# A change to a kernel

A Trainium2 kernel in raw Bass. Each change is traced through the code before it is run; then its result is given, and at the end why.

## The inputs

The reference program's inputs, by name, type and shape:

~~~text
x: float32 [16, 256, 256]
ctx_768: float32 [16, 120, 192]
L0_attn_in_proj_w: float32 [4, 768, 256]
L0_attn_in_proj_b: float32 [4, 768]
L0_attn_out_proj_w: float32 [4, 256, 256]
L0_attn_out_proj_b: float32 [4, 256]
L0_attn_ffn1_w: float32 [4, 1024, 256]
L0_attn_ffn1_b: float32 [4, 1024]
L0_attn_ffn2_w: float32 [4, 256, 1024]
L0_attn_ffn2_b: float32 [4, 256]
L0_attn_ln1_w: float32 [4, 256]
L0_attn_ln1_b: float32 [4, 256]
L0_attn_ln2_w: float32 [4, 256]
L0_attn_ln2_b: float32 [4, 256]
L0_attn_final_w: float32 [256]
L0_attn_final_b: float32 [256]
L0_xattn_Wq: float32 [256, 256]
L0_xattn_bq: float32 [256]
L0_xattn_Wk: float32 [192, 256]
L0_xattn_bk: float32 [256]
L0_xattn_Wv: float32 [192, 256]
L0_xattn_bv: float32 [256]
L0_xattn_W1: float32 [256, 512]
L0_xattn_b1: float32 [512]
L0_xattn_W2: float32 [512, 256]
L0_xattn_b2: float32 [256]
L0_ffn_W1: float32 [8, 256, 1024]
L0_ffn_b1: float32 [8, 1024]
L0_ffn_W2: float32 [8, 1024, 256]
L0_ffn_b2: float32 [8, 256]
L0_ffn_Wr: float32 [256, 8]
L0_ffn_br: float32 [8]
~~~

## The kernel

This version passes the check below. Parts that the changes do not touch are left out, as marked.

~~~python
from contextlib import ExitStack
import concourse.bass as bass
from concourse import mybir
ALU = mybir.AluOpType
ACT = mybir.ActivationFunctionType
AX = mybir.AxisListType
F32 = mybir.dt.float32
F16 = mybir.dt.float16
BF16 = mybir.dt.bfloat16
P = 128
D = 256
KD = D // P
# ... lines 13 to 15 left out
NG = N_TOK // GT
# ... lines 17 to 31 left out
    def __init__(self, sem, per, unit=1):
        self.sem, self.per, self.unit = sem, per, unit
    def credit(self):
        return self.per * self.unit
    def after(self, n, k=None):
        k = self.per if k is None else k
        return n * (self.per * self.unit) + (self.per + k) * self.unit
# ... lines 39 to 41 left out
    def __init__(self, sem, per, unit=1, spent=None):
        self.sem, self.start = (spent.sem, spent.after(L * NG - 1)) if spent else (sem, 0)
# ... lines 44 to 117 left out
class CrossStart:
    LAG = 5
    NORMS = 3
    SPLITS = ((0, 3 * KD * D), (3 * KD * D, 3 * KD * D + KD * F2), (3 * KD * D + KD * F2, 3 * KD * D + 2 * KD * F2 + KD * E))
    def __init__(self, sb, sem, shared, dram):
# ... lines 123 to 148 left out
        self.rooted = sig("rooted", n + 3 + 3 * NEWTON)
# ... lines 150 to 181 left out
    def joint_root(self, dve, n):
        stats, mean_var, var, square, slope, half, root, rooted = (
            self.stats, self.mean_var, self.var, self.square, self.slope, self.half, self.root, self.rooted)
        for i, g in enumerate((n, n - 1, n - self.LAG)):
# ... lines 186 to 188 left out
        for t in range(self.NORMS * TT):
            dve.bn_aggr(mean_var[:, t, :], stats[:, t, :]).then_inc(rooted.sem, 1)
        k = self.NORMS * TT
        dve.wait_ge(rooted.sem, rooted.after(n, k))
        dve.tensor_scalar(var[:, :], mean_var[:, :, 1], EPS, None, ALU.add).then_inc(rooted.sem, 1)
        dve.wait_ge(rooted.sem, rooted.after(n, k + 1))
        dve.tensor_scalar(half[:, :], var[:, :].bitcast(mybir.dt.int32), 1, None, ALU.logical_shift_right)\
           .then_inc(rooted.sem, 1)
        dve.wait_ge(rooted.sem, rooted.after(n, k + 2))
        dve.tensor_scalar(root[0][:, :].bitcast(mybir.dt.int32), half[:, :], -1.0, float(0x5F3759DF),
                          ALU.mult, ALU.add).then_inc(rooted.sem, 1)
        for i in range(NEWTON):
            k += 3
            y, new = root[i % 2], root[(i + 1) % 2]
            dve.wait_ge(rooted.sem, rooted.after(n, k))
            dve.tensor_tensor(square[:, :], y[:, :], y[:, :], ALU.mult).then_inc(rooted.sem, 1)
            dve.wait_ge(rooted.sem, rooted.after(n, k + 1))
            dve.scalar_tensor_tensor(slope[:, :], square[:, :], -0.5, var[:, :], ALU.mult, ALU.mult)\
               .then_inc(rooted.sem, 1)
            dve.wait_ge(rooted.sem, rooted.after(n, k + 2))
            dve.scalar_tensor_tensor(new[:, :], slope[:, :], 1.5, y[:, :], ALU.add, ALU.mult)\
               .then_inc(rooted.sem, 1)
    def scale_tiles(self, dve, i, n, src, out, done):
        rstd = self.root[NEWTON % 2]
        dve.wait_ge(self.rooted.sem, self.rooted.after(n))
# ... lines 214 to 240 left out
def decoder(nc, sb, sem, psum, shared, dram):
# ... lines 242 to 914 left out
    def _(dve):
        for s in (w_lo, qb_ready, ln1_steps, z1, xl1, mx_in, rd_in, on_in, ol, xo, ln2_steps, z2, xl2, y_x, h_l[1],
                  *start.stats_in, start.rooted, start.zf, start.z1):
# ... lines 918 to 1172 left out
def cross(nc, sb, sem, psum, shared, dram):
# ... lines 1174 to 1229 left out
    def has(n):
        return 0 <= n < NG
# ... lines 1232 to 1243 left out
        before = AT[stage, n, k] - R
# ... lines 1245 to 1693 left out
    def _(dve):
# ... lines 1695 to 1736 left out
        def last_scaled(n):
            start.scale_tiles(dve, 2, n + start.LAG, start.x_tiles(n), start.x_tiles(n), z2)
# ... lines 1739 to 1785 left out
        for n in BODIES:
# ... lines 1787 to 1827 left out
                outputs(n - 1, 3)
            if has(n):
                maxima(n, 2, 1)
            if has(n + 1):
                sum_low(n + 1, 1)
            if has(n - 1):
                outputs_low(n - 1, 0)
                outputs_low(n - 1, 1)
            if has(n):
                maxima(n, 3, 0)
            if has(n - 2):
                last_stats(n - 2)
            if has(n + 2) and n + 2 > 0:
                start.sum_stats(dve, n + 2)
            if has(n):
                maxima(n, 3, 1)
            if 1 < n + 3 < NG + start.LAG:
                start.joint_root(dve, n + 3)
            if has(n - 2):
                last_scaled(n - 2)
            if has(n + 2) and n + 2 > 0:
                sum_scaled(n + 2)
            if has(n + 1):
                maxima(n + 1, 0, 0)
            if n == 0:
                start.outputs_low(dve)
            if has(n - 3):
                router_weights(n - 3)
    @block.gpsimd
    def _(pool):
        for s in (ctx_l, qk_l, h_l, z1b):
            pool.sem_inc(s.sem, s.credit())
        pool.wait_ge(s_const, 16 * 3)
        def add_bias(n):
            pool.wait_ge(z1.sem, z1.after(n))
            pool.tensor_tensor(x[:, bass.ds(n * TT, TT), :], z[1][:, :, :], row["b2"].unsqueeze(1)
                               .to_broadcast([P, TT, D]), ALU.add).then_inc(z1b.sem, 1)
        def context_low(n):
            pool.wait_ge(ctx_h.sem, ctx_h.after(n))
            pool.tensor_tensor(ctx[n % 2][1][:, :, :], ctx32[:, :, :], ctx[n % 2][0][:, :, :], ALU.subtract)\
                .then_inc(ctx_l.sem, 1)
        def hidden_low(n, m):
            pool.wait_ge(h_h.sem, h_h.after(n, m + 1))
            pool.wait_ge(h_f.sem, h_f.after(n, m + 1))
            if m == 0:
                pool.wait_ge(Y_ps.sem, Y_ps.after(n - 1))
            pool.tensor_tensor(hT[1][:, m, :], h32[:, m, :], hT[0][:, m, :], ALU.subtract).then_inc(h_l.sem, 1)
        def first_pair_sum(p):
            if p == 5:
                pool.wait_ge(O_ps.sem, O_ps.after(NG - 1))
                pool.wait_ge(shared["first_x"], 16)
            wait(pool, x_sum, 0, X_SUM[p] - 1)
            if p == 6:
                wait(pool, x_lo[1], 0, 1)
            if p == 4:
                wait(pool, x_lo[0], 0, 2)
            pair_sum(pool, B, p).then_inc(x_sum.sem, 1)
        def first_pair_low(p):
            wait(pool, x_hi, 0, X_AT[p])
            pool.tensor_tensor(xB[1][:, p - 1, :], B[p], xB[0][:, p - 1, :], ALU.subtract)\
                .then_inc(x_lo[0 if p in X_LOW[0] else 1].sem, 1)
        def query_key_low(n, m):
            pool.wait_ge(qk_h.sem, qk_h.after(n, m + 1))
            pool.wait_ge(qk_f.sem, qk_f.after(n, m + 1))
            if m % 2 == 0:
                pool.wait_ge(heads_in[m // 2].sem, heads_in[m // 2].after(n - 1))
            width = GT if m % 2 == 0 else GB * S
            pool.tensor_tensor(QK[1][:, m, 0:width], qk32[:, m % 2, 0:width], QK[0][:, m, 0:width],
                               ALU.subtract).then_inc(qk_l.sem, 1)
        for n in BODIES:
            if has(n) and n > 1:
                start.add_first(pool, n, 0)
            if has(n) and n > 1:
                start.add_first(pool, n, 1)
                start.add_first(pool, n, 2)
            if n == NG + 2:
                first_pair_sum(5)
                first_pair_sum(7)
            if has(n - 3):
                hidden_low(n - 3, 0)
# ... lines 1908 to 1913 stand in the diff
                hidden_low(n - 3, 2)
                hidden_low(n - 3, 3)
            if n == NG + 2:
                for p in (3, 1, 2):
                    first_pair_low(p)
                first_pair_sum(6)
                first_pair_sum(4)
                for p in (5, 7, 6, 4):
                    first_pair_low(p)
            if has(n - 1):
                query_key_low(n - 1, 2)
                query_key_low(n - 1, 3)
            if has(n):
                context_low(n)
    block_ctx.close()
def expert_raw(shared, i):
    return shared["PR"][i].rearrange("p s n -> p (s n)")[:, 0:KD * F]
QUARTER = F // 2
assert QUARTER == GT
def blocks_of(at):
    return {(k, c): at[:, k, c * QUARTER:(c + 1) * QUARTER] for k in range(KD) for c in range(2)}
PRODUCTS = 7
def first_weight_blocks(shared):
    own = blocks_of(expert_raw(shared, 0).rearrange("p (k n) -> p k n", k=KD))
    s3 = shared["PR"][0].rearrange("p s n -> p (s n)")[:, KD * F:KD * F + QUARTER]
    return {1: own[0, 0], 2: own[1, 0], 4: own[1, 1], 5: own[0, 1], 6: own[0, 0], 3: own[1, 0], 7: s3}
def first_weight_sum(engine, A, p):
    out, a, b, op = {7: (A[7], A[1], A[5], ALU.subtract), 5: (A[5], A[5], A[4], ALU.add),
                     6: (A[6], A[5], A[1], ALU.subtract), 3: (A[3], A[2], A[6], ALU.subtract)}[p]
    return engine.tensor_tensor(out, a, b, op)
X_ORDER = (1, 2, 5, 3, 7, 6, 4)
X_AT = {p: i + 1 for i, p in enumerate(X_ORDER)}
X_SUM = {5: 1, 7: 2, 6: 3, 4: 4}
X_LOW = ((1, 2, 5), (3, 7, 6, 4))
def pair_blocks(shared):
    own = blocks_of(shared["stage"])
    t1 = shared["PR"][0].rearrange("p s n -> p (s n)")[:, KD * F + QUARTER:KD * F + 2 * QUARTER]
    return {1: own[0, 0], 2: own[1, 0], 3: own[1, 1], 5: t1, 7: own[0, 1], 6: own[1, 1], 4: own[1, 0]}
def pair_sum(engine, B, p):
    out, a, b = {5: (B[5], B[7], B[1]), 7: (B[7], B[3], B[7]), 6: (B[6], B[3], B[5]), 4: (B[4], B[2], B[6])}[p]
    return engine.tensor_tensor(out, a, b, ALU.subtract)
def first_pair_half(shared, h):
    at = shared["spare"][:, :].bitcast(F16)[:, h * PRODUCTS * GT:(h + 1) * PRODUCTS * GT]
    return at.rearrange("p (i n) -> p i n", i=PRODUCTS)
def expert_half(shared, h):
    at = (shared["QS"], shared["KS"])[h].rearrange("p j n -> p (j n)")[:, 0:PRODUCTS * QUARTER]
    return at.rearrange("p (i n) -> p i n", i=PRODUCTS)
def experts(nc, sb, sem, banks, shared, dram, out):
    x, weight, weight_ws = shared["x"], shared["expert_weight"], shared["expert_weight_ws"]
    HB, YB = banks[0:4], banks[4:8]
    NP, NI = NG // 2, KF // 2
    ROUNDS = E * NP * NI
    PT = 2 * TT
    w1 = [[expert_half(shared, h) for h in range(2)], [sb(f"e_w1_{h}", [P, PRODUCTS, QUARTER], F16) for h in range(2)]]
    w2_even = shared["VS16"].rearrange("p (h k n) -> p h k n", h=2, k=KF)
    w2 = [[w2_even[:, h] for h in range(2)], [sb(f"e_w2_{h}", [P, KF, D], F16) for h in range(2)]]
    w2_raw = expert_raw(shared, 1).rearrange("p (k n) -> p k n", k=KF)
    A = first_weight_blocks(shared)
    stage = shared["stage"]
    B = pair_blocks(shared)
    own_x = [sb(f"e_xB{h}", [P, NP - 1, PRODUCTS, GT], F16) for h in range(2)]
    xB = [[first_pair_half(shared, h), *(own_x[h][:, p] for p in range(NP - 1))] for h in range(2)]
    b1 = sb("e_b1", [P, E, KF], F32)
    b2 = [sb(f"e_b2_{i}", [P, 1, D], F32) for i in range(2)]
    PLACE = ((0, 0), (1, 1), (0, 1), (1, 0))
    h32 = [sb(f"e_h32_{i}", [P, 4, GT], F32) for i in range(2)]
    common = sb("e_common", [P, GT], F32)
    scaled = sb("e_scaled", [P, D], F32)
    hT = [[sb(f"e_hT{i}_{h}", [P, 2, 2 * GT], F16) for h in range(2)] for i in range(2)]
    z = stage.rearrange("p k (a d) -> p (k a) d", d=D)
    stats, mean_var = sb("e_stats", [P, PT, 6], F32), sb("e_mean_var", [P, PT, 2], F32)
    var, square, slope = (sb(f"e_{name}", [P, PT], F32) for name in ("var", "square", "slope"))
    half_bits = sb("e_half_bits", [P, PT], mybir.dt.int32)
    root = [sb(f"e_root{i}", [P, PT], F32) for i in range(2)]
    shift = sb("e_shift", [P, PT], F32)
    def count(name, per, unit=1, of=None):
        return Count(None if of else sem("e_" + name), per, unit, shared["spent"][of] if of else None)
    s_b1, b2_in = sem("e_b1_in"), [count(f"b2_in{i}", 1, 16) for i in range(2)]
    raw_in = [count(f"raw_in{i}", 1, 16) for i in range(2)]
    w_sum, w1_hi, w1_lo = count("w_sum", 4), count("w1_hi", PRODUCTS), count("w1_lo", PRODUCTS)
# ... lines 1994 to 2499 left out
~~~

## The check

Each version is built for the chip and then run in the instruction-level simulator with its race detector on. The run must end, and the outputs must be finite and agree with the reference within bounds. A version can fail by a data race, a semaphore race, a deadlock, NaN or inf, wrong values, a read of memory that it has not written, or a refusal by the build. The simulator fills memory that was never written with NaN and refuses most reads of bytes that still belong to an earlier tile. The race detector takes semaphore waits and drains, with what follows from them, as order. Queue order serves between TensorE's matmuls and transposes, except in the row-tile case below; on another engine it does not order a compute instruction's write after an earlier compute instruction's read, whatever the distance. It also counts as data races, when nothing orders them, two engines on one PSUM bank and 32-partition quadrant, reads included; two matmuls from different row tiles of one tiling mode into one bank and quadrant; and two Pool instructions in which different Q7 cores both read or both write the same 16 partitions, the cores being counted from each operand's start partition. A wait on an engine's compute instruction covers its earlier compute instructions. Most reads of SBUF or PSUM bytes last written under another tensor's name are refused, padding included.

## Change 1, to the kernel above

~~~diff
--- before.py
+++ after.py
@@ -1908,6 +1908,9 @@
             if has(n - 1):
                 query_key_low(n - 1, 0)
                 query_key_low(n - 1, 1)
+            if has(n - 1) and 1 < n + 3 < NG + start.LAG:
+                pool.wait_ge(start.rooted.sem, start.rooted.after(n + 3))
+            if has(n - 1):
                 add_bias(n - 1)
             if has(n - 3):
                 hidden_low(n - 3, 1)
~~~

### Trace

1. The diff has one hunk, in the Pool loop of `cross`. The old `if has(n - 1):` held `query_key_low(n - 1, 0)`, `query_key_low(n - 1, 1)` and `add_bias(n - 1)`. It is now split around `pool.wait_ge(start.rooted.sem, start.rooted.after(n + 3))`, guarded by `has(n - 1) and 1 < n + 3 < NG + start.LAG`. It touches the semaphore of `start.rooted` only; no buffer, PSUM bank, shape or data index changes.

2. Is any call lost in the split? `query_key_low(n - 1, 0)` and `(n - 1, 1)` stay above the wait. `add_bias(n - 1)` runs under an identical `has(n - 1)`. Pool's own order of data instructions is unchanged, and an extra wait adds order, never removes it. No new unordered access comes from this.

3. Is the threshold reachable in value? `sig("rooted", n + 3 + 3 * NEWTON)` sizes the signal, and `joint_root` increments once per `bn_aggr`, three times for var, half and the first root, then three times per Newton step. With `k = NORMS * TT`, that is k + 3 + 3 * NEWTON increments. `after(n)` is n * per + per, plus the initial credit scheme. `scale_tiles` uses the same `self.rooted.after(n)`, so the number is one that DVE reaches at the end of `joint_root(n)`. The value is sound; the time at which it is reached is the question.

4. Which trips take the wait? For n = 0, `has(-1)` is false, so there is none. For n = 1, `has(0)` holds and 1 < 4 < NG + 5, so Pool waits for `rooted.after(4)`. For a middle n = 2 it waits for `rooted.after(5)`. At the far end n = NG gives n + 3 = NG + 3 < NG + 5, so the wait is still taken; n = NG + 1 fails `has(n - 1)`. DVE calls `start.joint_root(dve, n + 3)` under `1 < n + 3 < NG + start.LAG`, so each awaited root is eventually issued in DVE body n, provided DVE gets there.

5. Can DVE finish `joint_root(4)` while Pool stands in body 1 before `add_bias(0)`? The call lies in DVE body 1, behind `maxima(1, 2, 1)`, `outputs(0, 3)`, `outputs_low(0, ...)`, `maxima(1, 3, 0)`, `start.sum_stats(dve, 3)` and `maxima(1, 3, 1)`. VectorE's queue is strict FIFO, as the Trainium skill on PSUM says, so all of those must go first.

6. What do those need from Pool? The maxima for group 1 range over heads of group 1, whose query and key low halves come from `query_key_low(1, m)`. Pool issues these under `if has(n - 1): query_key_low(n - 1, ...)`, thus in body 2. Pool is held in body 1. The body of `maxima` and the score matmuls are left out, so this link is by name only.

7. A second link goes through the root itself. `joint_root` loops over `(n, n - 1, n - self.LAG)`: for 4 that is groups 4, 3 and -1. Pool's part of the first norm is `start.add_first(pool, n, 0)`, `(n, 1)` and `(n, 2)` under `has(n) and n > 1`. The start at 2 matches the guard 1 < n + 3 of the joint roots. For group 3 that is Pool body 3, and for group 4 Pool body 4. `start.sum_stats(dve, 3)` in DVE body 1 follows group 3's first part. That lies beyond the new wait.

8. A middle trip confirms the skew. For n = 4 the third group of `joint_root(7)` is 2, preceded by `last_stats(2)`. Pool makes `hidden_low(n - 3, ...)`, so the hidden low halves of group 2 come in body 5, while Pool would wait in body 4. Pool's loop index therefore runs ahead of DVE's: Pool in body n + 3 serves DVE in body n. The added wait takes Pool's index for DVE's.

9. Could the initial `sem_inc` credit let the wait pass? The DVE preamble gives `start.rooted` its credit once. `after(4)` already counts that credit and needs all five uses 0 to 4, or their equivalent, completed. The credit does not cover it.

10. Weighing: the values and guards match, and no race is introduced. Pool waits in body 1 for a root that DVE computes after work fed by Pool bodies 2 to 4, so the cycle is Pool wait, `joint_root(4)`, DVE's earlier waits, later Pool instructions, on every schedule. The consumer waits are in omitted lines, but three separate links point the same way. The forecast is a deadlock.

Verdict before the run: it deadlocks (chance of passing: 6 in 100).

### Result

The version deadlocked.

~~~text
DeadlockException: Deadlock detected!
simulate(): machine quiescent with 21 timeline(s) still parked — deadlock:
  Core 0: DVE waits for PL, PL waits for DVE.
  Core 0: DVE is stuck at I-38171 (EventSemaphore, just before kernel.py:216): c_z1b (Sem185) is 1 and must be >= 2. PL I-39483 (TensorTensor, kernel.py:1863) would add 1, but comes 1 instruction after I-39482, where PL is stuck; 7 more instructions would add to it.
  Core 0: PL is stuck at I-39482 (EventSemaphore, just before kernel.py:1863): c_rooted (Sem116) is 96 and must be >= 144. DVE I-38219 (BNStatsAggregate, ke
~~~

## Why change 1 failed

Another version passed the same check. Against the failing version:

~~~diff
--- before.py
+++ after.py
@@ -1908,8 +1908,8 @@
             if has(n - 1):
                 query_key_low(n - 1, 0)
                 query_key_low(n - 1, 1)
-            if has(n - 1) and 1 < n + 3 < NG + start.LAG:
-                pool.wait_ge(start.rooted.sem, start.rooted.after(n + 3))
+            if has(n - 1) and n + 1 < NG + start.LAG:
+                pool.wait_ge(start.rooted.sem, start.rooted.after(n + 1))
             if has(n - 1):
                 add_bias(n - 1)
             if has(n - 3):
~~~

In its first trip with `has(n - 1)`, n = 1, Pool waits for `start.rooted.after(4)`. `after` gives (4 + 2) × per, and the message asks for 144, so per is 24. The value 96 is `after(2)`: DVE has finished `joint_root(2)`, which it issues in its body -1.

DVE then waits for `z1b` to reach 2. With a credit of 1 that is `after(0)`, the increment of `add_bias(0)`, and PL's TensorTensor for it stands directly behind PL's blocked wait. The DVE wait is in left-out lines. It likely belongs to `sum_scaled(1)`, which follows `joint_root(2)` and would refill `z[1]`, the buffer that `add_bias(0)` must first read. Even `joint_root(3)`, let alone `joint_root(4)`, lies behind that wait, so neither queue moves.

The repair changes the awaited index to `n + 1`. Pool body 1 then needs `after(2)` = 96, already reached, and body n needs the root that DVE issues in body n - 2, just before the likely consumer of `add_bias(n - 1)`. This cures the cycle; under `has(n - 1)` both guards admit the same trips, so the guard change plays no part.

The deciding rule, from the code and the message: a wait must not need increments queued on another engine behind a wait for this engine's later instruction. A chip would hang too, since the Trainium skill on hangs names unsatisfiable semaphore waits as a cause; not run.

The trace in hindsight. The forecast was right, but its named links are not the reported pair. Step 7 decided it, by showing that Pool's index runs ahead of DVE's. The reported link is nearer: `add_bias(0)` directly behind the new wait. Step 5 starts the search too late; DVE stopped before `joint_root(3)`.

Step 8 is false in "Pool in body n + 3 serves DVE in body n": its own example pairs Pool body 5 with DVE body 4, step 7's pairs body 3 with body 1, and `add_bias(0)` in body 1 likely serves DVE body -1. Step 10 leaves out the nearest link in "work fed by Pool bodies 2 to 4" and goes one body too far: the reported block needs Pool body 1 itself, nothing ahead of `joint_root(4)` needs body 4, and the message neither confirms nor refutes bodies 2 and 3. Steps 6 and 7 rested on left-out consumer waits. The result settles step 9: the credit does not cover the wait, 96 against 144.

To carry over. When a cross-engine wait is added to a software-pipelined loop, map both engines' loop indices to the same group and check first whether the awaited engine needs the instruction directly behind the new wait.
